# Layer-0 tile loop: the feature splitting (rest and lowest parts) moves from the vector engine to GpSimd, with the sync, scalar and buffer schedule adjusted

A Trainium2 kernel in raw Bass, reviewed for correctness before it was run.

## The reference

~~~python
import numpy as np
import jax
import jax.numpy as jnp
def _softmax(x, axis=-1):
    return jax.nn.softmax(x, axis=axis)
def _gelu(x):
    return jax.nn.gelu(x, approximate=True)
def _silu(x):
    return jax.nn.silu(x)
def _sigmoid(x):
    return jax.nn.sigmoid(x)
def _layernorm(x, axis=-1, eps=1e-05):
    m = jnp.mean(x, axis=axis, keepdims=True)
    v = jnp.var(x, axis=axis, keepdims=True)
    return (x - m) / jnp.sqrt(v + eps)
def _scatter_add(tgt, idx, src, axis=0):
    return tgt.at[idx].add(src)
def _segment_sum(src, seg, n):
    return jax.ops.segment_sum(src, seg, n)
kernel_name = 'mk_gnn_resnorm_d2_gnn_r16_c14c93'
def setup_inputs(seed: int=0):
    np.random.seed(seed)
    _w = jnp.asarray
    def _rec_inputs():
        import jax
        import jax.numpy as jnp
        _gk = jax.random.key(seed)
        x = -0.0009044 + 1 * jax.random.normal(jax.random.fold_in(_gk, 1), (6250, 16), jnp.float32)
        src = jax.random.randint(jax.random.fold_in(_gk, 2), (200000,), 0, 6250, jnp.int32)
        dst = jnp.minimum((6250 * jax.random.uniform(jax.random.fold_in(_gk, 3), (200000,)) ** 2.0).astype(jnp.int32), 99999)
        _o = jnp.argsort(dst, stable=True)
        src = src[_o]
        dst = dst[_o]
        edge_attr_16 = -3.57403e-05 + 0.999761 * jax.random.normal(jax.random.fold_in(_gk, 12), (200000, 16), jnp.float32)
        edge_attr_8 = -5.3897e-05 + 0.999841 * jax.random.normal(jax.random.fold_in(_gk, 13), (200000, 8), jnp.float32)
        node_vec1 = -0.00472126 + 0.997171 * jax.random.normal(jax.random.fold_in(_gk, 15), (6250, 1), jnp.float32)
        return (x, src, dst, edge_attr_16, edge_attr_8, node_vec1)
    x, src, dst, edge_attr_16, edge_attr_8, node_vec1 = _rec_inputs()
    def _L0_gnn_setup():
        import jax, jax.numpy as jnp
        import numpy as np
        N_NODES = 6250
        N_EDGES = 200000
        D_NODE = 16
        D_EDGE = 8
        D_HIDDEN = 16
        key = jax.random.key(seed)
        ks = jax.random.split(key, 8)
        node_features = jax.random.normal(ks[0], (N_NODES, D_NODE), dtype=jnp.float32)
        edge_attr_e3nn = jax.random.normal(ks[1], (N_EDGES, D_EDGE), dtype=jnp.float32)
        node_attr_scalar_raw = jax.random.normal(ks[2], (N_NODES, 1), dtype=jnp.float32)
        W_msg_tp = jax.random.normal(ks[3], (D_NODE, D_EDGE, D_HIDDEN), dtype=jnp.float32)
        W_msg_lin = jax.random.normal(ks[4], (D_HIDDEN, D_HIDDEN), dtype=jnp.float32)
        W_upd_tp = jax.random.normal(ks[5], (D_NODE, D_HIDDEN, D_HIDDEN), dtype=jnp.float32)
        W_upd_lin = jax.random.normal(ks[6], (D_HIDDEN, D_NODE), dtype=jnp.float32)
        edge_index = jax.random.randint(ks[7], (2, N_EDGES), 0, N_NODES, dtype=jnp.int64)
        return {'node_features': node_features, 'edge_attr_e3nn': edge_attr_e3nn, 'node_attr_scalar_raw': node_attr_scalar_raw, 'W_msg_tp': W_msg_tp, 'W_msg_lin': W_msg_lin, 'W_upd_tp': W_upd_tp, 'W_upd_lin': W_upd_lin, 'edge_index': edge_index}
    _L0_gnn_all = _L0_gnn_setup()
    _L0_gnn_in = {k: v for k, v in _L0_gnn_all.items() if k in ('W_msg_tp', 'W_msg_lin', 'W_upd_tp', 'W_upd_lin')}
    del _L0_gnn_all
    def _L1_gnn_setup():
        import jax, jax.numpy as jnp
        import numpy as np
        N_NODES = 1875
        N_EDGES = 18750
        IN_FEATS = 16
        OUT_FEATS = 16
        EDGE_DIM = 16
        key = jax.random.key(seed)
        ks = jax.random.split(key, 8)
        feat = jax.random.normal(ks[0], (N_NODES, IN_FEATS), dtype=jnp.float32)
        efeat = jax.random.normal(ks[1], (N_EDGES, EDGE_DIM), dtype=jnp.float32)
        W_msg = jax.random.normal(ks[2], (EDGE_DIM, IN_FEATS * OUT_FEATS), dtype=jnp.float32) * 0.1
        b_msg = jnp.zeros((IN_FEATS * OUT_FEATS,), dtype=jnp.float32)
        W_attn = jax.random.normal(ks[3], (EDGE_DIM, IN_FEATS * OUT_FEATS), dtype=jnp.float32) * 0.1
        b_attn = jnp.zeros((IN_FEATS * OUT_FEATS,), dtype=jnp.float32)
        src = jax.random.randint(ks[4], (N_EDGES,), 0, N_NODES, dtype=jnp.int32)
        dst = jax.random.randint(ks[5], (N_EDGES,), 0, N_NODES, dtype=jnp.int32)
        return {'feat': feat, 'efeat': efeat, 'W_msg': W_msg, 'b_msg': b_msg, 'W_attn': W_attn, 'b_attn': b_attn, 'src': src, 'dst': dst}
    _L1_gnn_all = _L1_gnn_setup()
    _L1_gnn_in = {k: v for k, v in _L1_gnn_all.items() if k in ('W_msg', 'b_msg', 'W_attn', 'b_attn')}
    del _L1_gnn_all
    return {'x': x, 'src': src, 'dst': dst, 'edge_attr_16': edge_attr_16, 'edge_attr_8': edge_attr_8, 'node_vec1': node_vec1, 'L0_gnn_W_msg_tp': _L0_gnn_in['W_msg_tp'], 'L0_gnn_W_msg_lin': _L0_gnn_in['W_msg_lin'], 'L0_gnn_W_upd_tp': _L0_gnn_in['W_upd_tp'], 'L0_gnn_W_upd_lin': _L0_gnn_in['W_upd_lin'], 'L1_gnn_W_msg': _L1_gnn_in['W_msg'], 'L1_gnn_b_msg': _L1_gnn_in['b_msg'], 'L1_gnn_W_attn': _L1_gnn_in['W_attn'], 'L1_gnn_b_attn': _L1_gnn_in['b_attn']}
def reference(x, src, dst, edge_attr_16, edge_attr_8, node_vec1, L0_gnn_W_msg_tp, L0_gnn_W_msg_lin, L0_gnn_W_upd_tp, L0_gnn_W_upd_lin, L1_gnn_W_msg, L1_gnn_b_msg, L1_gnn_W_attn, L1_gnn_b_attn):
    import jax
    import jax.numpy as jnp
    def _L0_gnn_ref(node_features, edge_attr_e3nn, node_attr_scalar_raw, W_msg_tp, W_msg_lin, W_upd_tp, W_upd_lin, edge_index):
        import jax, jax.numpy as jnp
        import numpy as np
        N_NODES = 6250
        N_EDGES = 200000
        D_NODE = 16
        D_EDGE = 8
        D_HIDDEN = 16
        n_nodes = node_features.shape[0]
        row = edge_index[0]
        col = edge_index[1]
        norm_msg_tp = 1.0 / np.float32(np.sqrt(D_NODE * D_EDGE))
        norm_upd_tp = 1.0 / np.float32(np.sqrt(D_NODE * D_HIDDEN))
        norm_lin = 1.0 / np.float32(np.sqrt(D_HIDDEN))
        x_j = node_features[col]
        m = jnp.einsum('ei,ej,ijh->eh', x_j, edge_attr_e3nn, W_msg_tp) * norm_msg_tp
        m = jax.nn.silu(m)
        m = m @ W_msg_lin * norm_lin
        agg = jax.ops.segment_sum(m, row, num_segments=n_nodes)
        u = jnp.einsum('ni,nh,ihk->nk', node_features, agg, W_upd_tp) * norm_upd_tp
        u = jax.nn.silu(u)
        u = u @ W_upd_lin * norm_lin
        return node_features + u
    def _L1_gnn_ref(feat, efeat, W_msg, b_msg, W_attn, b_attn, src, dst):
        import jax, jax.numpy as jnp
        import numpy as np
        N_NODES = 1875
        N_EDGES = 18750
        IN_FEATS = 16
        OUT_FEATS = 16
        EDGE_DIM = 16
        N, in_f = feat.shape
        E = efeat.shape[0]
        w_m = (efeat @ W_msg + b_msg).reshape(E, in_f, -1)
        w_a = (efeat @ W_attn + b_attn).reshape(E, in_f, -1)
        h_src = feat[src][:, :, None]
        e1 = w_m * h_src
        e2 = w_a * h_src
        seg_max = jax.ops.segment_max(e2, dst, num_segments=N)
        ex = jnp.exp(e2 - seg_max[dst])
        denom = jax.ops.segment_sum(ex, dst, num_segments=N)
        attn = ex / denom[dst]
        ft = jax.ops.segment_sum(e1 * attn, dst, num_segments=N)
        return ft.sum(axis=1)
    edge_index = jnp.stack([src, dst])
    x = _layernorm(x + _L0_gnn_ref(x, edge_attr_8, node_vec1, L0_gnn_W_msg_tp, L0_gnn_W_msg_lin, L0_gnn_W_upd_tp, L0_gnn_W_upd_lin, edge_index), axis=-1)
    x = _layernorm(x + _L1_gnn_ref(x, edge_attr_16, L1_gnn_W_msg, L1_gnn_b_msg, L1_gnn_W_attn, L1_gnn_b_attn, src, dst), axis=-1)
    return x
_drawn_inputs = setup_inputs
def setup_inputs(seed=0):
    import zlib
    import numpy as np
    out = dict(_drawn_inputs(seed))
    spreads = {'L1_gnn_b_msg': (0.0, 0.1), 'L1_gnn_b_attn': (0.0, 0.1)}
    factors = {}
    for name, (base, spread) in spreads.items():
        noise = np.random.default_rng([zlib.crc32(name.encode()), seed]).standard_normal(out[name].shape)
        drawn = base * np.exp(spread * noise) if base else spread * noise
        out[name] = jnp.asarray(drawn.astype(out[name].dtype))
    for name, factor in factors.items():
        out[name] = (out[name] * factor).astype(out[name].dtype)
    return out
~~~

## The kernel before

This version passed the check below.

Parts that the change does not touch are left out, as marked.

~~~python
from contextlib import ExitStack
import concourse.bass as bass
from concourse import mybir
F32 = mybir.dt.float32
F16 = mybir.dt.float16
BF16 = mybir.dt.bfloat16
I32 = mybir.dt.int32
ALU = mybir.AluOpType
ACT = mybir.ActivationFunctionType
AX = mybir.AxisListType.X
N = 6250
E = 200000
D = 16
DE = 8
P = 125
CH = E // P
J = 8
LANES = 128
B4 = 4
ROW8, ROW16 = 1000, 2000
WORDS = 3
LO = 8
HI = -(-N // LO)
NB = -(-HI // 128)
NG = NB * LO
NPAD = NB * 128 * LO
HIP = NB * 128
C = D * D
BIG = 1.0e38
SMP = 8
SBL = CH // SMP
PL = 128
TN = -(-N // PL)
RN = 10
NEAR = 5
GP = 128
G4 = 4
NTB = 5
NT = 214
GT = 2 * NT
U = 8
MW = 15
KS = 99
EW = 51
HI3, MID2, LOW1, ONE1 = 0, 3 * D, 5 * D, 6 * D
EMPTY, NEUTRAL = GP * GT, GP * GT + 1
ROWS = GP * GT + 2
SKIP = ROWS
assert GP * GT * G4 >= E + (G4 - 1) * N and J == 2 * G4
EPS = 1e-5
FULL = N // (128 * LO)
REST = (N - FULL * 128 * LO) // LO
LAST = N - FULL * 128 * LO - REST * LO
CUT = 512
SAMPLE_STEP = 9
SEARCHES = (TN + 1) // RN
assert SEARCHES * RN == TN + 1 and PL * TN >= N and CH % SMP == 0
BLOCK_STEP = SAMPLE_STEP + 2
TOTAL_STEP = BLOCK_STEP + TN + 1 + 7
PAY_STEP = TOTAL_STEP + 6
FILL_STEP = PAY_STEP + 5
OVER_STEP = FILL_STEP + 2
KEY_STEP = OVER_STEP + 1 + 4 + 4 + 1 + 2 + 2
GROUP_STEPS = KEY_STEP + 6
def gnn(nc, x, src, dst, ea16, ea8, node_vec1, Wmt, Wml, Wut, Wul, Wm, bm, Wa, ba, out):
    ctx = ExitStack()
    with ctx:
        def sb(name, shape, dt=F32):
            return ctx.enter_context(nc.sbuf_tensor(name, shape, dt))
        def sem(name):
            return ctx.enter_context(nc.semaphore(name))
        btab = nc.dram_tensor("btab", (NPAD, DE * D), F32, kind="Internal").ap()
        x1tab = nc.dram_tensor("x1tab", (NPAD, D), F32, kind="Internal").ap()
        smax = nc.dram_tensor("smax", (ROWS, C), F32, kind="Internal").ap()
        ssum = nc.dram_tensor("ssum", (ROWS, 2 * C), F32, kind="Internal").ap()
        lasttab = nc.dram_tensor("lasttab", (NPAD,), I32, kind="Internal").ap()
        stab = nc.dram_tensor("stab", (G4 + E + G4, WORDS), I32, kind="Internal").ap()
        tab8 = nc.dram_tensor("tab8", (G4 + E + G4, DE), F32, kind="Internal").ap()
        tab16 = nc.dram_tensor("tab16", (G4 + E + G4, D), F32, kind="Internal").ap()
        etab = nc.dram_tensor("etab", (GP, NT, J * EW), I32, kind="Internal").ap()
        meta1 = nc.dram_tensor("meta1", (GP, NT, MW), I32, kind="Internal").ap()
        gtab = nc.dram_tensor("gtab", (GP * GT, 4), F32, kind="Internal").ap()
# ... lines 83 to 128 left out
        def gsb(name, shape, dt=F32):
            return groups.enter_context(nc.sbuf_tensor(name, shape, dt))
# ... lines 131 to 147 left out
        pg = groups.enter_context(nc.psum_tensor("pg", [128, 2, CUT], F32))
# ... lines 149 to 156 left out
        with ExitStack() as st:
            def tsb(name, shape, dt=F32):
                return st.enter_context(nc.sbuf_tensor(name, shape, dt))
# ... lines 160 to 198 left out
            pt = st.enter_context(nc.psum_tensor("pt", [128, 2, CUT], F32))
            pb = st.enter_context(nc.psum_tensor("pb", [128, 2, 2, CUT], F32))
            block = st.enter_context(nc.Block())
            @block.sync
            def _(sp):
                sp.dma_start(smpi[:, :], dst.rearrange("(p a e) -> p a e", p=P, a=SMP)[:, :, 0], allow_slow_non_contiguous=True).then_inc(sample_in, 16)
                sp.dma_start(srci[:, :], src.rearrange("(p e) -> p e", p=P)).then_inc(index_in, 16)
                sp.wait_ge(consts_made, 12)
# ... lines 207 to 291 left out
            def _(v):
# ... lines 293 to 302 left out
                note(v.tensor_reduce(lanes_at[:, :], not_over[:, :, :], AX, ALU.add))
                note(v.tensor_tensor(lane_of[:, :, :], not_over[:, :, 0:PL], not_over[:, :, 1:PL + 1], ALU.subtract))
                v.wait_ge(g_step, count[0])
                link(v, v.scalar_tensor_tensor(out=within[:, :], in0=lanes_at[:, :], scalar=-float(TN), in1=smp[:, :],
                                               op0=ALU.mult, op1=ALU.add))
                link(v, v.tensor_tensor(under[:, :, :], bound[:, PL + 1:].unsqueeze(1).to_broadcast([P, SMP, TN + 1]),
                                        within[:, :].unsqueeze(2).to_broadcast([P, SMP, TN + 1]), ALU.is_gt))
                assert count[0] == SAMPLE_STEP
                v.wait_ge(consts_made, 4)
# ... lines 312 to 338 left out
                deg, num, run, has, final, lastg = (ngf[:, i, :] for i in range(6))
                link(v, v.tensor_tensor(deg, first[:, 1:], first[:, 0:TN], ALU.subtract))
                link(v, v.tensor_scalar(deg, deg, float(G4 - 1), None, ALU.add))
                link(v, v.tensor_copy(ngi[:, :], deg))
# ... lines 343 to 347 left out
                v.tensor_scalar(has, num, 0.0, None, ALU.is_gt)
                link(v, v.tensor_tensor(deg, run, num, ALU.subtract))
                v.wait_ge(g_pe, 2)
                link(v, v.tensor_copy(base[0:PL, 0:1], pg[0:PL, 1, 0:1]))
# ... lines 352 to 375 left out
                v.wait_ge(w_step, 1)
                v.tensor_tensor(w1r[:, :], w1f, w1p[:, 0, :], ALU.subtract).then_inc(w_step, 1)
                v.wait_ge(w_step, 2)
                v.tensor_copy(w1p[:, 1, :], w1r[:, :]).then_inc(w_step, 1)
                v.wait_ge(w_step, 3)
                v.tensor_tensor(w1r[:, :], w1r[:, :], w1p[:, 1, :], ALU.subtract).then_inc(w_step, 1)
                v.wait_ge(w_step, 4)
                v.tensor_copy(w1p[:, 2, :], w1r[:, :]).then_inc(w_step, 1)
            @block.tensor
            def _(pe):
# ... lines 386 to 400 left out
                for s in range(NG // 4):
# ... lines 402 to 404 left out
                    for r in range(4):
                        ins = pe.matmul(pb[:, (s // 2) % 2, s % 2, r * 128:(r + 1) * 128], xt[:, 4 * s + r, :], w0t[:, :],
                                        start=True, stop=True)
                    ins.then_inc(b_made, 1)
                pe.wait_ge(g_step, TOTAL_STEP)
                pe.matmul(pg[:, 1, 0:1], tri[0:PL, :], ngf[:, 2, TN - 1:TN], start=True, stop=True).then_inc(g_pe, 1)
            @block.scalar
            def _(act):
# ... lines 413 to 428 left out
                              ea8.rearrange("(q e) c -> q (e c)", e=ROW8 // DE)).then_inc(tables_in, 16)
                act.dma_start(tab16[G4:G4 + E, :].rearrange("(q e) c -> q (e c)", e=ROW16 // D),
                              ea16.rearrange("(q e) c -> q (e c)", e=ROW16 // D)).then_inc(tables_in, 16)
        with ExitStack() as st:
            def tsb(name, shape, dt=F32):
                return st.enter_context(nc.sbuf_tensor(name, shape, dt))
            mt = tsb("mt", [LANES, B4, MW], I32)
            hl = tsb("hl", [LANES, B4, J, WORDS], I32)
            hi = tsb("hi", [LANES, B4, J])
            e8 = tsb("e8", [LANES, B4, J, DE])
            e16 = tsb("e16", [LANES, B4, J, D])
            joined = tsb("joined", [LANES, B4, J, EW], I32)
            rest = tsb("rest", [LANES, 2, J, D])
            bg = tsb("bg", [LANES, B4, 2, D * DE])
            z = tsb("z", [LANES, 2, J, D, DE])
            msg = tsb("msg", [LANES, 2, J, D])
            sact = tsb("sact", [LANES, 2, J, D])
            s1 = tsb("s1", [LANES, 2, J, D], BF16)
            s2 = tsb("s2", [LANES, 2, J, D], BF16)
            s3 = tsb("s3", [LANES, 2, J, D], BF16)
            res = tsb("res", [LANES, 2, J, D])
            ohl = tsb("ohl", [LANES, 2, J, LO], BF16)
            stt = tsb("stt", [LANES, 2, 3, J, LO, D], BF16)
            ohh = tsb("ohh", [LANES, 2, J, HI], BF16)
            zb = tsb("zb", [LANES, CUT], BF16)
            fixed = tsb("fixed", [1, 2, 3 * C])
            ohx = tsb("ohx", [LANES, 2, J, LO, D], BF16)
            pagg = st.enter_context(nc.psum_tensor("pagg", [128, 2, CUT], F32))
            words_in = [sem(f"l0_words_in{h}") for h in range(B4)]
# ... lines 458 to 461 left out
            ones_made = sem("l0_ones_made")
            high_split = sem("l0_high_split")
            rest_split = sem("l0_rest_split")
            mid_split = sem("l0_mid_split")
            low_split = sem("l0_low_split")
            join_out = [sem(f"l0_join_out{h}") for h in range(B4)]
            z_done = sem("l0_z_done")
            msg_done = sem("l0_msg_done")
            hi_done = sem("l0_hi_done")
            act_done = sem("l0_act_done")
            res_done = sem("l0_res_done")
# ... lines 473 to 484 left out
            G = J // G4
            WINDOW, MASKS0, NODES0 = 0, 4, 13
            def steps(eng, body):
                for n in range(B4):
                    body(n, n, 0)
                with eng.Fori(1, NT // B4) as t:
                    for c in range(B4):
                        body(B4 * t + c, c, t)
                for n in range(NT // B4 * B4, NT):
                    body(n, n % B4, n // B4)
            def split(h, lo, hi):
                return joined[:, h, :, 0:EW - 1].bitcast(BF16)[:, :, lo:hi]
            @block.sync
            def _(sp):
                def load(k, c):
                    sp.dma_start(mt[:, c, :], meta1.rearrange("p t c -> p (t c)")[:, bass.ds(k * MW, MW)]).then_inc(meta_in[c], 16)
                def load_after(k, c):
                    sp.wait_ge(rest_split, k + 1)
                    sp.nop(nofuse=True)
                    load(k + B4, c)
                def store(k, c):
                    sp.wait_ge(low_split, k + 1)
                    sp.nop(nofuse=True)
                    sp.dma_start(etab.rearrange("p t c -> p (t c)")[:, bass.ds(k * J * EW, J * EW)],
                                 joined[:, c, :, :].rearrange("p j c -> p (j c)")).then_inc(join_out[c], 16)
                sp.wait_ge(gtab_out, 16 * TN)
                sp.dma_start(gt[:, :, :].rearrange("p t c -> p (t c)"),
                             gtab.rearrange("(p t) c -> p (t c)", p=GP)).then_inc(gtab_in, 16)
                sp.wait_ge(rows_made, 4)
                for r in range(2):
# ... lines 515 to 522 left out
                for n in range(1, B4):
                    load_after(n, n)
                    store(n - 1, n - 1)
                with sp.Fori(1, NT // B4 - 1) as t:
                    for c in range(B4):
                        load_after(B4 * t + c, c)
                        store(B4 * t + c - 1, (c - 1) % B4)
                for n in range(NT // B4 * B4 - B4, NT):
                    if n + B4 < NT:
                        load_after(n, n % B4)
                    store(n - 1, (n - 1) % B4)
                store(NT - 1, (NT - 1) % B4)
                for c in range(B4):
                    sp.wait_ge(join_out[c], 16 + 16 * ((NT + 3 - c) // B4))
                sp.wait_ge(table_cleared, 64)
            @block.gpsimd
            def _(g):
                g.memset(fixed[:, :, :], 0.0).then_inc(rows_made, 1)
                g.wait_ge(rows_made, 1)
                g.memset(fixed[:, 0, C:3 * C].rearrange("p (i a o) -> p i a o", i=D, a=2)[:, :, 0, :], 1.0).then_inc(rows_made, 1)
                g.memset(fixed[:, 1, 0:C], -BIG).then_inc(rows_made, 1)
                g.memset(fixed[:, 0, 0:C], 0.0).then_inc(rows_made, 1)
                g.wait_ge(tables_in, 32)
                def gather(k, c, t):
                    at = lambda w: bass.IndirectOffsetOnAxis(ap=mt[:, c, w:w + 1], axis=0)
                    g.wait_ge(meta_in[c], 16 * (t + 1))
                    if not isinstance(t, int) or t > 0:
                        g.wait_ge(z_done, 2 * (k - B4 + 1))
                        g.nop(nofuse=True)
                    for h in range(G):
                        g.indirect_dma_start(bg[:, c, h, :], None, btab, at(NODES0 + h)).then_inc(gathered[c], 16)
                    g.indirect_dma_start(e8[:, c, :, :].rearrange("p j c -> p (j c)"), None, tab8, at(WINDOW)).then_inc(gathered[c], 16)
                    if not isinstance(t, int) or t > 0:
                        g.wait_ge(ohl_done, k - B4 + 1)
                        g.nop(nofuse=True)
                        g.wait_ge(src_kept, k - B4 + 1)
                        g.nop(nofuse=True)
                    g.indirect_dma_start(hl[:, c, :, :].rearrange("p j c -> p (j c)"), None, stab, at(WINDOW)).then_inc(words_in[c], 16)
                    if not isinstance(t, int) or t > 0:
                        g.wait_ge(rest_split, k - B4 + 1)
                        g.nop(nofuse=True)
                    g.indirect_dma_start(e16[:, c, :, :].rearrange("p j c -> p (j c)"), None, tab16, at(WINDOW)).then_inc(features_in[c], 16)
                steps(g, gather)
            @block.vector
            def _(v):
                v.memset(zb[:, :], 0.0).then_inc(zeroed, 1)
                for h in range(B4):
                    v.memset(split(h, ONE1, 2 * (EW - 1)), 1.0).then_inc(ones_made, 1)
                v.sem_inc(used, 2)
                def group_words():
                    v.wait_ge(gtab_in, 16)
                    for f in range(4):
                        note(v.tensor_tensor_scan(fill[:, f, :], gt[:, :, f], gt[:, :, f], -1.0, ALU.max, ALU.max))
                    v.wait_ge(g_step, count[0])
                    link(v, v.tensor_copy(prep[:, :], fill[:, :, GT - 1]))
                    assert count[0] == FILL_STEP
# ... lines 579 to 590 left out
                    mask = lambda lo, n: m1[:, :, lo:lo + n].bitcast(F32)
                    link(v, v.tensor_tensor(aa, grp[:, :], gfirst, ALU.subtract))
                    link(v, v.scalar_tensor_tensor(out=aa, in0=aa, scalar=float(G4), in1=begin, op0=ALU.mult, op1=ALU.add))
                    by_pair = lambda t: t.rearrange("p (t g) -> p t g", g=2)
# ... lines 595 to 597 left out
                    link(v, v.tensor_scalar(by_pair(lowest)[:, :, 0], by_pair(lowest)[:, :, 1], -float(G4), None, ALU.add))
                    v.tensor_tensor(d1, aa, lowest, ALU.subtract)
                    link(v, v.tensor_tensor(d2, end, lowest, ALU.subtract))
                    slot = iota_lo[:, 0:G4].unsqueeze(1).to_broadcast([GP, GT, G4])
                    v.tensor_tensor(va[:, :, :], slot, d1.unsqueeze(2).to_broadcast([GP, GT, G4]), ALU.is_ge)
                    link(v, v.tensor_tensor(vb[:, :, :], slot, d2.unsqueeze(2).to_broadcast([GP, GT, G4]), ALU.is_lt))
                    link(v, v.tensor_tensor(va[:, :, :], va[:, :, :], vb[:, :, :], ALU.mult))
                    v.tensor_scalar(mask(4, J), va[:, :, :].rearrange("p (t g) j -> p t (g j)", g=2), 3 * BIG, -3 * BIG, ALU.mult, ALU.add)
# ... lines 606 to 615 left out
                    assert count[0] == KEY_STEP
                    v.tensor_tensor(ends[:, 6:7], ends[:, 0:1], ends[:, 1:2], ALU.is_equal)
                    link(v, v.tensor_reduce(ends[:, 3:4], d1, AX, ALU.add))
                    link(v, v.tensor_scalar(ends[:, 3:4], ends[:, 3:4], iota_p[:, 0:1], -1.0, ALU.add, ALU.add))
                    v.tensor_scalar(ends[:, 5:6], ends[:, 3:4], -1.0, float(NEUTRAL), ALU.mult, ALU.add)
                    link(v, v.tensor_scalar(iota_p[:, 1:2], iota_p[:, 0:1], float(GT - 1), None, ALU.add))
                    link(v, v.scalar_tensor_tensor(out=ends[:, 5:6], in0=ends[:, 5:6], scalar=ends[:, 6:7], in1=ends[:, 3:4],
                                                op0=ALU.mult, op1=ALU.add))
                    link(v, v.tensor_copy(hrow[:, :], ends[:, 5:6]))
                    v.wait_ge(g_pe, 5)
                    link(v, v.tensor_scalar(ends[:, 2:3], pg[:, 0, 0:1], -1.0, None, ALU.add))
                    assert count[0] == GROUP_STEPS, count[0]
                def rest_of(k, c):
                    v.wait_ge(high_split, k + 1)
                    v.tensor_tensor(rest[:, c % 2, :, :], e16[:, c, :, :], split(c, HI3, HI3 + D), ALU.subtract).then_inc(rest_split, 1)
                def lowest_of(k, c):
                    v.wait_ge(mid_split, k + 1)
                    v.tensor_tensor(split(c, LOW1, LOW1 + D), rest[:, c % 2, :, :], split(c, MID2, MID2 + D), ALU.subtract).then_inc(low_split, 1)
                def messages(k, c, t):
                    h = c % 2
                    v.wait_ge(gathered[c], 16 * (G + 1) * (t + 1))
                    for g in range(G):
                        these = slice(g * G4, (g + 1) * G4)
                        v.tensor_tensor(z[:, h, these, :, :],
                                        bg[:, c, g, :].rearrange("p (h j) -> p h j", h=D).unsqueeze(1).to_broadcast([LANES, G4, D, DE]),
                                        e8[:, c, these, :].unsqueeze(2).to_broadcast([LANES, G4, D, DE]), ALU.mult).then_inc(z_done, 1)
                    v.wait_ge(words_in[c], 16 * (t + 1))
                    v.wait_ge(meta_in[c], 16 * (t + 1))
                    hilo = hl[:, c, :, :].bitcast(F32)
                    v.tensor_tensor(hi[:, c, :], hilo[:, :, 0], mt[:, c, MASKS0:MASKS0 + J].bitcast(F32), ALU.add).then_inc(hi_done, 1)
                    v.wait_ge(z_done, 2 * k + 2)
                    v.tensor_reduce(msg[:, h, :, :], z[:, h, :, :, :], AX, ALU.add).then_inc(msg_done, 1)
                    v.tensor_tensor(ohl[:, h, :, :], iota_lo[0:LANES, :].unsqueeze(1).to_broadcast([LANES, J, LO]),
                                    hilo[:, :, 1].unsqueeze(2).to_broadcast([LANES, J, LO]), ALU.is_equal).then_inc(ohl_done, 1)
                def stationaries(k, c):
                    h = c % 2
                    v.wait_ge(used, k + 1)
                    v.wait_ge(act_done, 2 * k + 2)
                    v.tensor_tensor(res[:, h, :, :], sact[:, h, :, :], s1[:, h, :, :], ALU.subtract).then_inc(res_done, 1)
                    rest_of(k, c)
                    v.wait_ge(hi_done, k + 1)
                    for i in range(J):
                        v.tensor_scalar(ohh[:, h, i, :], iota_hi[0:LANES, :], hi[:, c, i:i + 1], None,
                                        ALU.is_equal).then_inc(ohh_done, 1)
                        if i == 0:
                            v.wait_ge(res_done, k + 1)
                            v.tensor_copy(s2[:, h, :, :], res[:, h, :, :]).then_inc(s2_done, 1)
                        if i == 2:
                            v.wait_ge(s2_done, k + 1)
                            v.tensor_tensor(s3[:, h, :, :], res[:, h, :, :], s2[:, h, :, :], ALU.subtract).then_inc(s3_done, 1)
                            lowest_of(k, c)
                        if i == 1:
                            v.wait_ge(ohx_done, k + 1)
                        if i in (3, 4, 5):
                            part = (s1, s2, s3)[i - 3]
                            if i == 5:
                                v.wait_ge(s3_done, k + 1)
                            v.tensor_tensor(stt[:, h, i - 3, :, :, :],
                                            part[:, h, :, :].unsqueeze(2).to_broadcast([LANES, J, LO, D]),
                                            ohx[:, h, :, :, :],
                                            ALU.mult).then_inc(stt_done, 1)
                group_words()
                messages(0, 0, 0)
                with v.Fori(0, NT // B4) as t:
                    for c in range(B4):
                        messages(B4 * t + c + 1, (c + 1) % B4, t + (c + 1) // B4)
                        stationaries(B4 * t + c, c)
                for k in range(NT // B4 * B4, NT):
                    if k + 1 < NT:
                        messages(k + 1, (k + 1) % B4, (k + 1) // B4)
                    stationaries(k, k % B4)
                v.memset(aggt[:, HI:HIP], 0.0)
                v.wait_ge(summed, 1)
                v.tensor_copy(aggt[:, 0:CUT], pagg[:, 0, :]).then_inc(agg_copied, 1)
                v.tensor_copy(aggt[:, CUT:HI], pagg[:, 1, 0:HI - CUT]).then_inc(agg_copied, 1)
            @block.scalar
            def _(act):
                for h in range(B4):
                    act.sem_inc(join_out[h], 16)
                act.wait_ge(ones_made, B4)
                def middle(k, c):
                    act.wait_ge(rest_split, k + 1)
                    act.copy(split(c, MID2, LOW1).rearrange("p j (a c) -> p j a c", a=2),
                             rest[:, c % 2, :, :].unsqueeze(2).to_broadcast([LANES, J, 2, D])).then_inc(mid_split, 1)
                def one_tile(k, c, t):
                    h = c % 2
                    act.wait_ge(join_out[c], 16 * (t + 1))
                    act.wait_ge(words_in[c], 16 * (t + 1))
                    act.copy(joined[:, c, :, EW - 1], hl[:, c, :, 2]).then_inc(src_kept, 1)
                    act.wait_ge(features_in[c], 16 * (t + 1))
                    act.copy(split(c, HI3, MID2).rearrange("p j (a c) -> p j a c", a=3),
                             e16[:, c, :, :].unsqueeze(2).to_broadcast([LANES, J, 3, D])).then_inc(high_split, 1)
                    act.wait_ge(ohl_done, k + 1)
                    act.copy(ohx[:, h, :, :, :], ohl[:, h, :, :].unsqueeze(3).to_broadcast([LANES, J, LO, D])).then_inc(ohx_done, 1)
                    act.wait_ge(msg_done, k + 1)
                    act.activation(sact[:, h, :, :], msg[:, h, :, :], ACT.Silu, scale=float((D * DE) ** -0.5)).then_inc(act_done, 1)
                    act.activation(s1[:, h, :, :], msg[:, h, :, :], ACT.Silu, scale=float((D * DE) ** -0.5)).then_inc(act_done, 1)
                    middle(k, c)
                with act.Fori(0, NT // B4) as t:
                    for c in range(B4):
                        one_tile(B4 * t + c, c, t)
                for n in range(NT // B4 * B4, NT):
                    one_tile(n, n % B4, n // B4)
            @block.tensor
            def _(pe):
                pe.wait_ge(zeroed, 1)
                pe.matmul(pagg[:, 0, :], zb[:, 0:128], zb[:, :], start=True, stop=False, skip_group_check=True)
                pe.matmul(pagg[:, 1, 0:HI - CUT], zb[:, 0:128], zb[:, 0:HI - CUT], start=True, stop=False, skip_group_check=True)
                pe.wait_ge(g_step, FILL_STEP)
                pe.transpose(pg[0:4, 0, 0:128], prep[:, :], ident[:, :]).then_inc(g_pe, 1)
                pe.wait_ge(g_step, OVER_STEP)
                pe.transpose(pg[:, 1, 0:4], pre[:, 1, :], ident[0:4, 0:4]).then_inc(g_pe, 1)
                pe.wait_ge(g_step, KEY_STEP)
                pe.matmul(pg[:, 0, 0:1], shift[:, :], ends[:, 4:5], start=True, stop=True).then_inc(g_pe, 1)
                def one_tile(k, c, t):
                    h = c % 2
                    pe.wait_ge(stt_done, 3 * k + 3)
                    pe.wait_ge(ohh_done, J * k + J)
                    for i in range(J):
                        for a in range(3):
                            w = stt[:, h, a, i, :, :].rearrange("p l c -> p (l c)")
                            pe.matmul(pagg[:, 0, :], w, ohh[:, h, i, 0:CUT], start=False, stop=False, skip_group_check=True)
                            ins = pe.matmul(pagg[:, 1, 0:HI - CUT], w, ohh[:, h, i, CUT:HI], start=False, stop=False,
                                            skip_group_check=True)
                    ins.then_inc(used, 1)
                steps(pe, one_tile)
                pe.matmul(pagg[:, 0, :], zb[:, 0:128], zb[:, :], start=False, stop=True, skip_group_check=True)
                pe.matmul(pagg[:, 1, 0:HI - CUT], zb[:, 0:128], zb[:, 0:HI - CUT], start=False, stop=True,
                          skip_group_check=True).then_inc(summed, 1)
        groups.close()
        def layer_norm(v, step, base):
# ... lines 747 to 750 left out
            v.wait_ge(step, base + 2)
            v.tensor_tensor(a(yc), a(y), stat[:, 1, :].unsqueeze(2).to_broadcast([128, NG, D]), ALU.subtract).then_inc(step, 1)
            v.wait_ge(step, base + 3)
            v.tensor_tensor(a(y), a(yc), a(yc), ALU.mult).then_inc(step, 1)
# ... lines 755 to 759 left out
        def layer_norm_end(v, step, base, root):
# ... lines 761 to 763 left out
            v.wait_ge(step, base + 1)
            v.tensor_tensor(a(y), a(yc), stat[:, 0, :].unsqueeze(2).to_broadcast([128, NG, D]), ALU.mult).then_inc(step, 1)
            return base + 2
        with ExitStack() as st:
            def tsb(name, shape, dt=F32):
                return st.enter_context(nc.sbuf_tensor(name, shape, dt))
# ... lines 770 to 774 left out
            pa = st.enter_context(nc.psum_tensor("pa", [128, 2, CUT], F32))
            pc = st.enter_context(nc.psum_tensor("pc", [128, 2, CUT], F32))
            pu = st.enter_context(nc.psum_tensor("pu", [128, 2, CUT], F32))
            pv = st.enter_context(nc.psum_tensor("pv", [128, 2, CUT], F32))
# ... lines 779 to 793 left out
            def _(pe):
                for b in range(NB):
                    ins = pe.matmul(bank(pa, b), aggt[:, b * 128:(b + 1) * 128], wlin[:, :], start=True, stop=True)
                ins.then_inc(agg_made, 1)
                for s in range(NG // 2):
                    if s >= 2:
                        pe.wait_ge(prod_done, s - 1)
                    for r in range(2):
                        ins = pe.matmul(pc[:, s % 2, r * C:(r + 1) * C], xt[:, 2 * s + r, :], wu[0:D, :], start=True, stop=True)
                    ins.then_inc(c_made, 1)
                pe.wait_ge(us_done, 1)
# ... lines 805 to 808 left out
                for b in range(NB):
                    ins = pe.matmul(bank(pv, b), ut[:, b, :], wul[:, :], start=True, stop=True)
                ins.then_inc(v_made, 1)
            @block.vector
            def _(v):
# ... lines 814 to 821 left out
                for s in range(NG // 2):
# ... lines 823 to 825 left out
                    v.tensor_tensor(prod[:, s % 2, :, :, :], pc[:, s % 2, :].rearrange("p (r h k) -> p r h k", r=2, h=D),
                                    ag[:, 2 * s:2 * s + 2, :].unsqueeze(3).to_broadcast([128, 2, D, D]),
                                    ALU.mult).then_inc(prod_done, 1)
                    v.wait_ge(prod_done, s + 1)
# ... lines 830 to 853 left out
        with ExitStack() as st:
            def tsb(name, shape, dt=F32):
                return st.enter_context(nc.sbuf_tensor(name, shape, dt))
# ... lines 857 to 865 left out
            pt = st.enter_context(nc.psum_tensor("pt1", [128, J, 128], BF16))
            gap = st.enter_context(nc.psum_tensor("gap", [128, C], F32))
            pw = st.enter_context(nc.psum_tensor("pw", [128, 4, CUT], F32))
            ps = st.enter_context(nc.psum_tensor("ps", [128, 2, CUT], F32))
# ... lines 870 to 893 left out
            H = J // 2
            MS = 5
            FIRST_NEG, SECOND_NEG, KEEP, MASKS, FORGET = 1, 2, 3, 4, 12
# ... lines 897 to 917 left out
            def _(sp):
# ... lines 919 to 943 left out
                for q in range(4):
                    sp.wait_ge(stored[q], 32 * ((NT + 3 - q) // 4))
            @block.gpsimd
            def _(g):
                g.memset(state[:, 3, :], 0.0).then_inc(primed, 1)
                g.wait_ge(primed, 1)
                def body(t, q):
                    if at := tile(t, q, 3):
                        n, b, r = at
                        g.wait_ge(tile_in[b], 32 * (r + 1))
                        wait(g, w_used, 2 + H * (n - 3) if not isinstance(n, int) or n >= 4 else 0)
                        wait(g, fourth_used, n - 3)
                        g.nop(nofuse=True)
# ... lines 957 to 1016 left out
            def _(pe):
# ... lines 1018 to 1021 left out
                def body(t, q):
                    def weigh(at, i):
# ... lines 1024 to 1028 left out
                        pe.matmul(pw[:, i % 4, :], et[:, b % 2, i, :], w99[:, :],
                                  start=True, stop=True).then_inc(w_made, 1)
                    def total(at, i):
                        n, b, r = at
# ... lines 1033 to 1059 left out
                    if now:
                        n, b, r = now
                        pe.wait_ge(chain, MS * n + 5)
                        pe.matmul(gap[:, :], nident[:, :], state[:, b % 4, 0:C], start=False, stop=True).then_inc(gap_done, 1)
                    if done:
                        n, b, r = done
# ... lines 1066 to 1081 left out
            def _(v):
# ... lines 1083 to 1123 left out
                def less_most(at, half):
# ... lines 1125 to 1127 left out
                    v.tensor_tensor(s, s, channels(state[:, b % 4, half * C:(half + 1) * C]).unsqueeze(1).to_broadcast([GP, H, D, D]),
                                    ALU.subtract).then_inc(less, 1)
                def products(at, half):
                    n, b, r = at
# ... lines 1132 to 1170 left out
        with ExitStack() as st:
            def tsb(name, shape, dt=F32):
                return st.enter_context(nc.sbuf_tensor(name, shape, dt))
# ... lines 1174 to 1196 left out
            pm = st.enter_context(nc.psum_tensor("pm", [128, 5, 4, 128], F32))
# ... lines 1198 to 1204 left out
            LAST_STEP = 22
# ... lines 1206 to 1219 left out
            FS = 7
# ... lines 1221 to 1286 left out
            def _(v):
                def sums_of_heads_and_tails():
# ... lines 1289 to 1301 left out
                    for s in range(2):
                        v.tensor_copy(both[:, s, :].rearrange("p (i a o) -> p i a o", i=D, a=2),
                                      ht[:, s, 0:C].rearrange("p (i o) -> p i o", i=D).unsqueeze(2).to_broadcast([GP, D, 2, D])).then_inc(m_beside, 1)
                    v.wait_ge(turned, 1)
                    n = 0
# ... lines 1307 to 1325 left out
                    v.tensor_tensor(wgt[:, :, :], cs[:, 0, :, :, :].rearrange("c f p s -> c f (p s)"), top[:, :, :],
                                    ALU.subtract).then_inc(step, 1)
                    v.wait_ge(step, 20)
                    v.tensor_tensor(dec[:, :, 1:], dec[:, :, 1:], top[:, :, 1:], ALU.subtract).then_inc(step, 1)
                def seq(a, f):
                    return cs[:, a, f, :, :].rearrange("c p s -> c (p s)")
# ... lines 1332 to 1344 left out
                def merged_features():
# ... lines 1346 to 1356 left out
                    v.wait_ge(m_step, 4)
                    v.tensor_tensor(ym[:, :, :], xm[:, :, :], mft[:, :, :], ALU.subtract).then_inc(m_step, 1)
                    v.wait_ge(m_step, 5)
                    v.tensor_reduce(mstat[:, 0, :], ym[:, :, :], AX, ALU.add).then_inc(m_step, 1)
                    v.wait_ge(m_step, 6)
                    v.tensor_scalar(mstat[:, 1, :], mstat[:, 0, :], 1.0 / D, None, ALU.mult).then_inc(m_step, 1)
                    v.wait_ge(m_step, 7)
                    v.tensor_tensor(ymc[:, :, :], ym[:, :, :], mstat[:, 1, :].unsqueeze(2).to_broadcast([GP, 2, D]), ALU.subtract).then_inc(m_step, 1)
                    v.wait_ge(m_step, 8)
                    v.tensor_tensor(ym[:, :, :], ymc[:, :, :], ymc[:, :, :], ALU.mult).then_inc(m_step, 1)
# ... lines 1367 to 1370 left out
                def merged_end():
                    v.wait_ge(m_root, 1)
                    v.reciprocal(mstat[:, 0, :], mstat[:, 2, :]).then_inc(n_step, 1)
                    v.wait_ge(n_step, 1)
                    v.tensor_tensor(ym[:, :, :], ymc[:, :, :], mstat[:, 0, :].unsqueeze(2).to_broadcast([GP, 2, D]), ALU.mult).then_inc(m_step, 1)
                def features(b):
                    s, t = tab[:, b % NTB, :, 0, :], tab[:, b % NTB, :, 1, :]
# ... lines 1378 to 1407 left out
                v.wait_ge(f_step, FS * NB)
                v.tensor_tensor(y[:, :, :, :], y[:, :, :, :], ft[:, :, :, :], ALU.subtract).then_inc(n_step, 1)
                v.wait_ge(n_step, 2)
                base = layer_norm(v, n_step, 2)
# ... lines 1412 to 1439 left out
_INS = ['x', 'src', 'dst', 'edge_attr_16', 'edge_attr_8', 'node_vec1', 'L0_gnn_W_msg_tp', 'L0_gnn_W_msg_lin',
        'L0_gnn_W_upd_tp', 'L0_gnn_W_upd_lin', 'L1_gnn_W_msg', 'L1_gnn_b_msg', 'L1_gnn_W_attn', 'L1_gnn_b_attn']
_OUTS = [((N, D), 'float32')]
def kernel(**inputs):
# ... lines 1444 to 1449 left out
    for name in _INS:
        a = _np.ascontiguousarray(inputs[name])
        arrays[f"in_{name}_dram"] = a
        args.append(nc.dram_tensor(f"in_{name}_dram", a.shape, _mybir.dt.from_np(a.dtype), kind="ExternalInput").ap())
    for i, (shape, dtype) in enumerate(_OUTS):
        dt = _mybir.dt.from_np(_np.dtype(dtype))
        args.append(nc.dram_tensor(f"out_{i}_dram", shape, dt, kind="ExternalOutput").ap())
# ... lines 1457 to 1460 left out
~~~

## The change

The two subtractions that split each edge feature into high, middle and low BF16 parts leave the busy vector engine and run on GpSimd, between the gathers of later tiles. `rest` grows from two to four slots so that a tile's remainder can live longer. The scalar engine makes the middle part one tile late so that it does not stall on GpSimd. The sync engine releases the metadata slot on `hi_done` and `high_split` instead of `rest_split`.

~~~diff
--- before.py
+++ after.py
@@ -437,9 +437,9 @@
             hi = tsb("hi", [LANES, B4, J])
             e8 = tsb("e8", [LANES, B4, J, DE])
             e16 = tsb("e16", [LANES, B4, J, D])
             joined = tsb("joined", [LANES, B4, J, EW], I32)
-            rest = tsb("rest", [LANES, 2, J, D])
+            rest = tsb("rest", [LANES, B4, J, D])
             bg = tsb("bg", [LANES, B4, 2, D * DE])
             z = tsb("z", [LANES, 2, J, D, DE])
             msg = tsb("msg", [LANES, 2, J, D])
             sact = tsb("sact", [LANES, 2, J, D])
@@ -498,9 +498,11 @@
             def _(sp):
                 def load(k, c):
                     sp.dma_start(mt[:, c, :], meta1.rearrange("p t c -> p (t c)")[:, bass.ds(k * MW, MW)]).then_inc(meta_in[c], 16)
                 def load_after(k, c):
-                    sp.wait_ge(rest_split, k + 1)
+                    sp.wait_ge(hi_done, k + 1)
+                    sp.nop(nofuse=True)
+                    sp.wait_ge(high_split, k + 1)
                     sp.nop(nofuse=True)
                     load(k + B4, c)
                 def store(k, c):
                     sp.wait_ge(low_split, k + 1)
@@ -542,8 +544,16 @@
                 g.memset(fixed[:, 0, C:3 * C].rearrange("p (i a o) -> p i a o", i=D, a=2)[:, :, 0, :], 1.0).then_inc(rows_made, 1)
                 g.memset(fixed[:, 1, 0:C], -BIG).then_inc(rows_made, 1)
                 g.memset(fixed[:, 0, 0:C], 0.0).then_inc(rows_made, 1)
                 g.wait_ge(tables_in, 32)
+                def rest_of(k, c):
+                    g.wait_ge(high_split, k + 1)
+                    g.nop(nofuse=True)
+                    g.tensor_tensor(rest[:, c, :, :], e16[:, c, :, :], split(c, HI3, HI3 + D), ALU.subtract).then_inc(rest_split, 1)
+                def lowest_of(k, c):
+                    g.wait_ge(mid_split, k + 1)
+                    g.nop(nofuse=True)
+                    g.tensor_tensor(split(c, LOW1, LOW1 + D), rest[:, c, :, :], split(c, MID2, MID2 + D), ALU.subtract).then_inc(low_split, 1)
                 def gather(k, c, t):
                     at = lambda w: bass.IndirectOffsetOnAxis(ap=mt[:, c, w:w + 1], axis=0)
                     g.wait_ge(meta_in[c], 16 * (t + 1))
                     if not isinstance(t, int) or t > 0:
@@ -558,12 +568,19 @@
                         g.wait_ge(src_kept, k - B4 + 1)
                         g.nop(nofuse=True)
                     g.indirect_dma_start(hl[:, c, :, :].rearrange("p j c -> p (j c)"), None, stab, at(WINDOW)).then_inc(words_in[c], 16)
                     if not isinstance(t, int) or t > 0:
+                        if not isinstance(k, int) or k > B4:
+                            lowest_of(k - B4 - 1, (c + B4 - 1) % B4)
+                        rest_of(k - B4, c)
                         g.wait_ge(rest_split, k - B4 + 1)
                         g.nop(nofuse=True)
                     g.indirect_dma_start(e16[:, c, :, :].rearrange("p j c -> p (j c)"), None, tab16, at(WINDOW)).then_inc(features_in[c], 16)
                 steps(g, gather)
+                for n in range(NT - B4, NT):
+                    lowest_of(n - 1, (n - 1) % B4)
+                    rest_of(n, n % B4)
+                lowest_of(NT - 1, (NT - 1) % B4)
             @block.vector
             def _(v):
                 v.memset(zb[:, :], 0.0).then_inc(zeroed, 1)
                 for h in range(B4):
@@ -624,14 +641,8 @@
                     link(v, v.tensor_copy(hrow[:, :], ends[:, 5:6]))
                     v.wait_ge(g_pe, 5)
                     link(v, v.tensor_scalar(ends[:, 2:3], pg[:, 0, 0:1], -1.0, None, ALU.add))
                     assert count[0] == GROUP_STEPS, count[0]
-                def rest_of(k, c):
-                    v.wait_ge(high_split, k + 1)
-                    v.tensor_tensor(rest[:, c % 2, :, :], e16[:, c, :, :], split(c, HI3, HI3 + D), ALU.subtract).then_inc(rest_split, 1)
-                def lowest_of(k, c):
-                    v.wait_ge(mid_split, k + 1)
-                    v.tensor_tensor(split(c, LOW1, LOW1 + D), rest[:, c % 2, :, :], split(c, MID2, MID2 + D), ALU.subtract).then_inc(low_split, 1)
                 def messages(k, c, t):
                     h = c % 2
                     v.wait_ge(gathered[c], 16 * (G + 1) * (t + 1))
                     for g in range(G):
@@ -651,9 +662,8 @@
                     h = c % 2
                     v.wait_ge(used, k + 1)
                     v.wait_ge(act_done, 2 * k + 2)
                     v.tensor_tensor(res[:, h, :, :], sact[:, h, :, :], s1[:, h, :, :], ALU.subtract).then_inc(res_done, 1)
-                    rest_of(k, c)
                     v.wait_ge(hi_done, k + 1)
                     for i in range(J):
                         v.tensor_scalar(ohh[:, h, i, :], iota_hi[0:LANES, :], hi[:, c, i:i + 1], None,
                                         ALU.is_equal).then_inc(ohh_done, 1)
@@ -662,9 +672,8 @@
                             v.tensor_copy(s2[:, h, :, :], res[:, h, :, :]).then_inc(s2_done, 1)
                         if i == 2:
                             v.wait_ge(s2_done, k + 1)
                             v.tensor_tensor(s3[:, h, :, :], res[:, h, :, :], s2[:, h, :, :], ALU.subtract).then_inc(s3_done, 1)
-                            lowest_of(k, c)
                         if i == 1:
                             v.wait_ge(ohx_done, k + 1)
                         if i in (3, 4, 5):
                             part = (s1, s2, s3)[i - 3]
@@ -695,9 +704,9 @@
                 act.wait_ge(ones_made, B4)
                 def middle(k, c):
                     act.wait_ge(rest_split, k + 1)
                     act.copy(split(c, MID2, LOW1).rearrange("p j (a c) -> p j a c", a=2),
-                             rest[:, c % 2, :, :].unsqueeze(2).to_broadcast([LANES, J, 2, D])).then_inc(mid_split, 1)
+                             rest[:, c, :, :].unsqueeze(2).to_broadcast([LANES, J, 2, D])).then_inc(mid_split, 1)
                 def one_tile(k, c, t):
                     h = c % 2
                     act.wait_ge(join_out[c], 16 * (t + 1))
                     act.wait_ge(words_in[c], 16 * (t + 1))
@@ -709,14 +718,18 @@
                     act.copy(ohx[:, h, :, :, :], ohl[:, h, :, :].unsqueeze(3).to_broadcast([LANES, J, LO, D])).then_inc(ohx_done, 1)
                     act.wait_ge(msg_done, k + 1)
                     act.activation(sact[:, h, :, :], msg[:, h, :, :], ACT.Silu, scale=float((D * DE) ** -0.5)).then_inc(act_done, 1)
                     act.activation(s1[:, h, :, :], msg[:, h, :, :], ACT.Silu, scale=float((D * DE) ** -0.5)).then_inc(act_done, 1)
-                    middle(k, c)
-                with act.Fori(0, NT // B4) as t:
+                    if not isinstance(k, int) or k > 0:
+                        middle(k - 1, (c + B4 - 1) % B4)
+                for n in range(B4):
+                    one_tile(n, n, 0)
+                with act.Fori(1, NT // B4) as t:
                     for c in range(B4):
                         one_tile(B4 * t + c, c, t)
                 for n in range(NT // B4 * B4, NT):
                     one_tile(n, n % B4, n // B4)
+                middle(NT - 1, (NT - 1) % B4)
             @block.tensor
             def _(pe):
                 pe.wait_ge(zeroed, 1)
                 pe.matmul(pagg[:, 0, :], zb[:, 0:128], zb[:, :], start=True, stop=False, skip_group_check=True)
~~~

## The check

The check is the build for the chip, then a run in the instruction-level simulator with its race detector on. The run must end, and the outputs must be finite and agree with the reference within bounds. The ways it can end:

A. it passes
B. a data race: two accesses to the same memory (SBUF, PSUM or DRAM) that nothing orders, a PSUM bank conflict among them
C. a semaphore race: a wait that different increments can meet, or an increment or clear that is not ordered with a wait and can change what the wait sees
D. deadlock or hang: instructions wait on each other for ever, whether the build finds the cycle, the simulator stops, or the run times out
E. NaN or inf turns up in an output or on the way
F. wrong values: finite, but they differ from the reference by more than the check allows
G. a read of memory that was never written or still holds another tile's data, or an access out of bounds
H. the build refuses the kernel: no space, an operand or instruction that the hardware rules do not allow, or a check of the builder such as low-precision accumulation
I. the chip stops the program with an error

## The review, before the run

**Least trusted: the guard on `lowest_of` in `gather`.** The line is `if not isinstance(k, int) or k > B4: lowest_of(k - B4 - 1, (c + B4 - 1) % B4)`. `steps` peels only tiles 0 to 3, then runs `with eng.Fori(1, NT // B4) as t` with `k = B4 * t + c`. There `k` is a loop expression and never an `int`, so `k > B4` is not tested. The only integer `k` reaching the guard are 212 and 213.

On the first trip, t = 1 and c = 0 give k = 4. The code therefore runs `lowest_of(-1, 3)`. Its wait is `mid_split >= 0`, which passes at once. Two things follow.

1. The instruction reads `rest[:, 3]` and the MID2 part of `joined` slot 3.
   - `rest` slot 3 is first written by `rest_of(3)`, issued in `gather(7)`, and MID2 of slot 3 by `middle(3)`. Neither has happened.
   - The bytes are unwritten or left over from the first phase's tensors. Many of those cover only P = 125 partitions, while this instruction reads 128.
   - The result lands in LOW1 of slot 3, which `lowest_of(3)` later overwrites.

2. It increments `low_split` once too often.
   - The loop gives 208 calls (tiles -1 to 206), the two remainder tiles give 207 and 208, and the tail gives 209 to 213. The total is 215 for 214 tiles.
   - `store(k, c)` waits for `low_split >= k + 1`, now met when `lowest_of(k - 1)` finishes.
   - `store(0)` is released by the bogus call. Its immediate predecessor on sync is `load_after(1)`, which needs `hi_done` 2 and `high_split` 2.
   - `middle(0)` waits for `rest_of(0)`, issued after the bogus call, and `lowest_of(0)` runs in `gather(5)`. Nothing orders the DMA's read of `joined[:, 0]` against either write. Every later store is one tile early in the same way.

The scalar engine has a similar guard, but it peels four tiles and its loop starts at k = 4, so only k = 0 must skip `middle`. That one is correct.

**Checked and found safe**
- `rest_of` count: 208 + 2 + 4 = 214, tiles 0 to 213, matching `rest_split` waits.
- `middle` count: k = 1 to 213 give tiles 0 to 212, plus the final call, 214 in all.
- `mt` reuse: `hi_done` follows the vector's waits on `gathered`, `words_in` and the mask read. `high_split` follows `features_in`. All gathers and the mask read of tile k precede the reload.
- `e16` reuse: `rest_of(k - B4)` waits for `high_split`, and the gather waits for `rest_split`, so both readers finish first.
- `rest` reuse over four slots: `rest_of(k)` waits for `high_split` of tile k. That waits for `join_out` of tile k-4, intended to follow its `lowest_of`; the middle copy is ordered through `mid_split`.
- `ohx`, `sact` and `s1` reuse still follows `ohl_done` and `msg_done`, which come after tile k-2's vector reads.
- Deadlock: `gather(k)` needs `load_after(k-4)`, which sits behind `store(k-6)`. That needs `lowest_of(k-6)`, issued in `gather(k-1)`. `lowest_of(k-5)` needs `middle(k-5)` at the end of scalar tile k-4, whose gathers are already issued. No cycle.
- Engine rules: the operands are all SBUF. The Trainium skill's GPSIMD page forbids PSUM to this engine, and elementwise subtraction is merely slower there.
- Space: `rest` grows by 1 KiB per partition, and the tensors shown for this phase total roughly 78 KiB.

**How it shows first.** The bogus read comes earliest. If the simulator refuses stale or unwritten bytes, or stops on NaN, the report is G or E. In this hand-allocated phase the bytes may carry finite leftovers, and the result is overwritten. The unordered pair of `store(0)` against `middle(0)` and `lowest_of(0)` occurs regardless, and the race detector should see it.

A 0.02, B 0.46, C 0.02, D 0.03, E 0.14, F 0.04, G 0.27, H 0.01, I 0.01

Forecast: B

## The result

The version read memory that it had not written, or went out of bounds.

~~~text
RuntimeError: Attempt to read data for sbuf tensor rest (id: 79) accessed memory that's potentially conflicting with
  - whole (line 159, 
~~~

## The repair

A later version passed the same check. Against the failing version:

~~~diff
--- before.py
+++ after.py
@@ -569,19 +569,25 @@
                         g.nop(nofuse=True)
                     g.indirect_dma_start(hl[:, c, :, :].rearrange("p j c -> p (j c)"), None, stab, at(WINDOW)).then_inc(words_in[c], 16)
                     if not isinstance(t, int) or t > 0:
                         if not isinstance(k, int) or k > B4:
                             lowest_of(k - B4 - 1, (c + B4 - 1) % B4)
                         rest_of(k - B4, c)
                         g.wait_ge(rest_split, k - B4 + 1)
                         g.nop(nofuse=True)
                     g.indirect_dma_start(e16[:, c, :, :].rearrange("p j c -> p (j c)"), None, tab16, at(WINDOW)).then_inc(features_in[c], 16)
-                steps(g, gather)
+                for n in range(2 * B4):
+                    gather(n, n % B4, n // B4)
+                with g.Fori(2, NT // B4) as t:
+                    for c in range(B4):
+                        gather(B4 * t + c, c, t)
+                for n in range(NT // B4 * B4, NT):
+                    gather(n, n % B4, n // B4)
                 for n in range(NT - B4, NT):
                     lowest_of(n - 1, (n - 1) % B4)
                     rest_of(n, n % B4)
                 lowest_of(NT - 1, (NT - 1) % B4)
             @block.vector
             def _(v):
                 v.memset(zb[:, :], 0.0).then_inc(zeroed, 1)
                 for h in range(B4):
                     v.memset(split(h, ONE1, 2 * (EW - 1)), 1.0).then_inc(ones_made, 1)
~~~

## Why

**The fault.** The guard in `gather` is `if not isinstance(k, int) or k > B4:`, with `lowest_of(k - B4 - 1, (c + B4 - 1) % B4)` under it. It is meant to skip tile 4, the only tile that passes the outer `t > 0` test with a negative `k - B4 - 1`. It can skip it only if `k` is a Python integer there.

In the failing version `gather` is run by `steps`. That helper unrolls tiles 0 to 3 and then opens `with eng.Fori(1, NT // B4) as t`, with `k` given as `B4 * t + c`. Inside the loop `not isinstance(k, int)` is true, so `k > B4` is never tested. The loop body is also one body for all trips, so the first trip cannot differ from the others.

On the trip t = 1 at c = 0, k is 4, and GpSimd executes `lowest_of(-1, 3)`.

1. Its wait is `g.wait_ge(mid_split, k + 1)` with k = -1, so it waits for 0 and passes.
2. It reads `rest[:, 3, :, :]`.
3. In the code printed, only `rest_of` writes `rest`. In program order `rest_of(0)` comes after this instruction and fills slot 0. `rest_of(3)`, the first writer of slot 3, is issued in `gather(7)`.

So slot 3 has had no writer when it is read.

**The message.** It reports a read of `rest` on bytes that conflict with `whole (line 159, `. Counting on from the mark "lines 149 to 156 left out", line 159 is the `return st.enter_context(nc.sbuf_tensor(name, shape, dt))` of the first phase's `tsb`. `whole` is thus a tensor of that earlier phase, and `rest` now lies on bytes it held. No write of `rest` had taken them over.

Every other read of `rest` follows its own write. `middle` waits for `rest_split` at `k + 1`. `lowest_of` with k of 0 or more waits for `mid_split` at `k + 1`, which `middle` raises.

**The repair.** `for n in range(2 * B4): gather(n, n % B4, n // B4)` unrolls tiles 0 to 7, and `with g.Fori(2, NT // B4) as t` starts at k = 8. For k = 4 the guard is now an integer test, `4 > 4`, and the call is dropped. For k = 5, 6 and 7 it makes `lowest_of(0)`, `lowest_of(1)` and `lowest_of(2)`. The loop goes on with `lowest_of(3)`. `t` is the integer 1 for tiles 4 to 7, so `t > 0` still issues `rest_of(0)` to `rest_of(3)`.

This is a cure, because the instruction no longer exists. It also removes a second consequence, the extra `low_split` increment.

| `lowest_of` calls | failing version | repaired version |
|---|---|---|
| unrolled tiles | 0 | 3 |
| loop | 208 | 204 |
| two tiles after the loop | 2 | 2 |
| tail | 5 | 5 |
| total | 215 | 214 |

With 215, `sp.wait_ge(low_split, k + 1)` in `store` passes one tile early.

The guard is unchanged. The replacement's loop over the last two tiles only repeats what `steps` did there, and had no part in the fault.

**What is not settled.** The message is cut off. It does not name the instruction, the slot, or the rest of the conflict list. The race behind the early stores was not run, since the simulator stopped first.

## On a chip

By the code, it would probably go wrong there too, though this was not run: the stale result in LOW1 of slot 3 is overwritten by `lowest_of(3)`, but the extra `low_split` increment lets each `store` read `joined` before that tile's lowest part is written, so `etab` could receive stale parts depending on timing. Nothing shown says that a chip would object to the stale read itself.

## The review in hindsight

The review named the cause exactly: the guard that is not tested inside the loop, the call `lowest_of(-1, 3)`, the wait for 0, the unwritten slot 3 and the 215th increment. It then chose B, where the result was G.

The step that went wrong is the last one: "In this hand-allocated phase the bytes may carry finite leftovers, and the result is overwritten." The review had allowed that the simulator might refuse such bytes, but it gave more weight to the leftover bytes from the first phase being readable. The tool's refusal rests on whose bytes they are, whatever values they hold.

The order follows from the code, and the review had it right. The race at `store(0)` is released by `low_split` reaching 1, and the `.then_inc(low_split, 1)` that raises it belongs to the very instruction that makes the bad read. The read therefore has to come before the race. The review wrote "The bogus read comes earliest" and still gave the larger chance to the later event.

## What to carry to other kernels

When a guard tests `isinstance(k, int)`, list the values of `k` that are integers and compare them with the trip the guard is meant to skip. If that trip lies inside a `Fori` where `k` is a loop expression and not an `int`, a guard of the form `not isinstance(k, int) or ...` does not act on it; the repair here unrolls the trip. A stage that works on an earlier tile needs its first few trips written out with numbers, negative tile indices included, because a wait for 0 passes at once. Where one stray instruction causes both a bad read and a later race through its own increment, the read comes first.
